# A change to a kernel

A Trainium2 kernel in raw Bass. Each change is traced through the code before it is run; then its result is given, and at the end why.

## The inputs

From the reference program:

~~~python
kernel_name = 'mk_flamingo_gated_d2_seqx_r4_af06a6'
~~~

The reference program's inputs, by name, type and shape:

~~~text
x: float32 [2, 1024, 256]
ctx_2048: float32 [2, 77, 512]
mask_BxS2_if0: int32 [2, 77]
g_xattn: float32 [2]
g_ffn: float32 [2]
L0_xattn_W_in: float32 [256, 256]
L0_xattn_b_in: float32 [256]
L0_xattn_g_res: float32 [256]
L0_xattn_g_init: float32 [512]
L0_ffn_Wr: float32 [256, 8]
L0_ffn_br: float32 [8]
L0_ffn_W1: float32 [8, 256, 1024]
L0_ffn_b1: float32 [8, 1024]
L0_ffn_W2: float32 [8, 1024, 256]
L0_ffn_b2: float32 [8, 256]
L1_xattn_w_qkv: float32 [768, 256]
L1_xattn_w_proj: float32 [256, 256]
L1_xattn_b_proj: float32 [256]
L1_ffn_gate_w: float32 [32, 256]
L1_ffn_w1: float32 [32, 256, 192]
L1_ffn_w3: float32 [32, 256, 192]
L1_ffn_w2: float32 [32, 192, 256]
L1_ffn_e_bias: float32 [32]
~~~

## The kernel

This version passes the check below. Parts that the changes do not touch are left out, as marked.

~~~python
from contextlib import ExitStack, contextmanager
import numpy as np
import concourse.bass as bass
from concourse import mybir
F32 = mybir.dt.float32
BF16 = mybir.dt.bfloat16
F16 = mybir.dt.float16
U32 = mybir.dt.uint32
I32 = mybir.dt.int32
ALU = mybir.AluOpType
ACT = mybir.ActivationFunctionType
AX = mybir.AxisListType
P = 128
B, S, D = 2, 1024, 256
DK = D // P
NTOK = B * S
NTILE = NTOK // P
TPB = S // P
CL, CD = 77, 512
HB = 512
# ... lines 21 to 24 left out
NT0 = (NTOK * K0 - E0) // P + E0
NT1 = (NTOK * K1 - E1) // P + E1
# ... lines 27 to 30 left out
KEYS = CL + S
# ... lines 32 to 53 left out
class Chain:
    def __init__(self, eng, sem, carrier=None):
        self.eng, self.sem, self.base, self.k, self.it, self.per, self.carrier = eng, sem, 0, 0, None, 0, carrier
    def __call__(self, ins):
        self.k += 1
        ins.then_inc(self.sem, 1)
        at = self.base + self.k
        self.eng.wait_ge(self.sem, at if self.it is None else self.it * self.per + at)
        if self.carrier is not None:
            self.eng.sem_inc(self.carrier, 1)
    @contextmanager
    def turns(self, it, per, times):
        self.base, self.k, self.it, self.per = self.base + self.k, 0, it, per
        yield
        assert self.k == per, (self.k, per)
        self.base, self.k, self.it = self.base + per * times, 0, None
def tile_loop(eng, n, ring, body):
# ... lines 71 to 73 left out
    with eng.Fori(1, 1 + turns) as t:
# ... lines 75 to 78 left out
def skewed(eng, turns, ahead, behind):
    ahead(0)
    with eng.Fori(0, turns - 1) as t:
# ... lines 82 to 84 left out
def moments(ch, nc, stats, n, mean, var, ve, tmp, eps):
    v = nc.vector
    v.tensor_tensor(tmp[0], stats[:, :, 1], stats[:, :, 4], ALU.add)
    v.tensor_tensor(tmp[1], stats[:, :, 1], stats[:, :, 4], ALU.subtract)
# ... lines 89 to 94 left out
def make_env(nc, ctx, a, out):
# ... lines 96 to 103 left out
    e.sem = new_semaphore
# ... lines 105 to 107 left out
    e.scr = sb("scratch", [P, NTILE * D])
# ... lines 109 to 135 left out
    e.ps = ctx.enter_context(nc.psum_tensor("ps", [P, 8, HB], F32))
    def dram(name, shape, dt=F32):
        return nc.dram_tensor(name, shape, dt, kind="Internal").ap()
    e.xn = [dram("xn0", [NTOK, D]), dram("xn1", [NTOK, D])]
    e.y = [dram("y0", [NTOK * K0 + P, D]), dram("y1", [NT1 * P, D])]
    e.qp = dram("q_parts", [3, D, NTOK], BF16)
    e.kp = dram("k_parts", [3, D, B, KEYS], BF16)
    def carve(off, shape, dt=F32, base=e.arena):
        n = int(np.prod(shape))
        words = n * (2 if dt in (BF16, F16) else 4) // 4
        v = base[:].rearrange("p a b -> p (a b)") if len(base.shape) == 3 else base[:]
        v = v[:, off // 4: off // 4 + words]
        if dt != F32:
            v = v.bitcast(dt)
        if len(shape) == 2:
            v = v.rearrange("p (a b) -> p a b", b=shape[1])
        if len(shape) == 3:
            v = v.rearrange("p (a b c) -> p a b c", b=shape[1], c=shape[2])
        if len(shape) == 4:
            v = v.rearrange("p (a b c d) -> p a b c d", b=shape[1], c=shape[2], d=shape[3])
        return v
    e.carve = carve
    e.w1 = carve(W1_0, [E0, DK, H0])
    e.w2 = carve(W2_0, [E0, HK0, D])
    e.w13 = carve(0, [E1, DK, 2 * I1])
    e.w2b = carve(W2_1, [E1, 2, D])
    o = e.b2_at = ARENA0_END
    e.b2bc = carve(o, [E0, D]); o += E0 * D * 4
    e.wqkv_at = o
    e.wqkvT = carve(o, [DK, 3 * D]); o += DK * 3 * D * 4
    e.ctx = carve(o, [B, CD])[0:CL]; o += B * CD * 4
    e.b1T = carve(o, [E0 * HK0]); o += E0 * HK0 * 4
    e.wr = carve(o, [DK, E0]); o += DK * E0 * 4
    e.br = carve(o, [E0]); o += E0 * 4
    e.free0 = o
    e.dep = carve(o, [B, D]); o += B * D * 4
    e.plug = carve(o, [NTOK], BF16); o += NTOK * 2
    e.winT = carve(o, [DK, D]); o += DK * D * 4
    e.free1 = o
    o = TOP
    e.wprojT = carve(o, [DK, D]); o += DK * D * 4
    e.bproj = carve(o, [D]); o += D * 4
    e.gateT = carve(o, [DK, E1])
    return e
def prepare(e):
    nc, a, ps = e.nc, e.a, e.ps
    sem = e.sem
# ... lines 183 to 190 left out
    room = [[e.arena, e.free1, TOP], [e.scr, 0, NTILE * D * 4], [e.small, 0, P * 4]]
    def buf(shape, dt=F32):
        size = int(np.prod(shape)) * (2 if dt == BF16 else 4)
        for part in room:
            if part[1] + size <= part[2]:
                part[1] += size
                return e.carve(part[1] - size, shape, dt, base=part[0])
        raise ValueError("no room for " + str(shape))
# ... lines 199 to 212 left out
    iota_t = e.xg[:].rearrange("p a b -> p (a b)")[0:CL, 0:S]
# ... lines 214 to 236 left out
    with nc.Block() as block:
        @block.sync
        def _(sp):
            def load(dst, src, loaded):
                sp.dma_start(dst, src, allow_slow_non_contiguous=True).then_inc(loaded, 16)
# ... lines 242 to 248 left out
            for dst, src in (
# ... lines 250 to 253 left out
            ):
                load(dst, src, win_in)
            load(wqkv, a["L1_xattn_w_qkv"].rearrange("(k p) d -> p k d", p=P), wqkv_in)
            for dst, src in (
# ... lines 258 to 265 left out
            ):
                load(dst, src, small_in)
# ... lines 268 to 272 left out
        def _(pool):
# ... lines 274 to 278 left out
            g.affine_select(out=tri, in_=tri, compare_op=ALU.is_ge, fill=0.0, base=0, pattern=[[1, CL]], channel_multiplier=-1)
            g.affine_select(out=earlier, in_=earlier, compare_op=ALU.is_gt, fill=0.0, base=0, pattern=[[-1, CL]], channel_multiplier=1)
            g.iota(iota_t, pattern=[[1, S]], base=0, channel_multiplier=0, allow_small_or_imprecise_dtypes=True)
# ... lines 282 to 284 left out
            g.affine_select(out=e.ident[:], in_=e.ident[:], compare_op=ALU.not_equal, fill=1.0, base=0, pattern=[[-1, P]], channel_multiplier=1).then_inc(ident_set, 1)
            for k, w in enumerate(decay):
                ch(g.affine_select(out=tdec, in_=tdec, compare_op=ALU.not_equal, fill=w, base=-k, pattern=[[1, CL]], channel_multiplier=-1))
# ... lines 288 to 292 left out
            g.affine_select(out=e.identb[:], in_=e.identb[:], compare_op=ALU.not_equal, fill=1.0, base=0, pattern=[[-1, P]], channel_multiplier=1)
            g.affine_select(out=e.not_earlier[:], in_=e.not_earlier[:], compare_op=ALU.is_gt, fill=-1.0, base=0, pattern=[[1, P]], channel_multiplier=-1)
            g.iota(e.iota[:], pattern=[[1, P]], base=0, channel_multiplier=0, allow_small_or_imprecise_dtypes=True)
            g.iota(e.iota_p[:], pattern=[[0, 1]], base=0, channel_multiplier=1, allow_small_or_imprecise_dtypes=True)
        @block.tensor
        def _(pe):
# ... lines 299 to 316 left out
            for b in range(B):
                pe.wait_ge(begun_ready, b + 1)
                for h in range(S // HB):
                    nc.tensor.matmul(ps[0:CL, CNTB + 2 * b + h, :], counts_bc[:, b, :], begun[:, b, h * HB:(h + 1) * HB], start=True, stop=True)
# ... lines 321 to 323 left out
        def _(act):
            def copies(first, end):
                for n in range(first, end):
                    rows, dst, scale = turn[n][1:]
                    act.wait_ge(tr_raw, n + 1)
                    if scale is None:
                        nc.scalar.activation(dst, ps[:, TRB + n % NTR, 0:rows], ACT.Copy).then_inc(tr_done, 1)
                    else:
                        nc.scalar.activation(dst, ps[:, TRB + n % NTR, 0:rows], ACT.Copy, scale=scale).then_inc(tr_done, 1)
# ... lines 333 to 347 left out
        def _(dve):
# ... lines 349 to 363 left out
            ch(v.tensor_scalar(wrap, bidx, 0.0, float(S), ALU.is_lt, ALU.mult))
# ... lines 365 to 397 left out
def depool_mixer(e):
    nc, ps, sem = e.nc, e.ps, e.sem
# ... lines 400 to 404 left out
    xn = e.carve(0, [U, D], base=e.scr)
    xT = e.carve(U * D * 4, [U, DK, P], base=e.scr)
    oh = e.carve(2 * U * D * 4, [U, P], base=e.scr)
    with nc.Block() as block:
        @block.vector
        def _(dve):
# ... lines 411 to 414 left out
            for b in range(B):
                ch(v.tensor_scalar(e.plug[0:CL, b * S:(b + 1) * S], ps[0:CL, CNTB + 2 * b:CNTB + 2 * b + 2, :].rearrange("p a b -> p (a b)"), -1.0, 0.0, ALU.add, ALU.max))
# ... lines 417 to 458 left out
        def _(act):
            def norm(t, u):
# ... lines 461 to 463 left out
                nc.scalar.activation(xn[:, u, :], e.x[:, i, :], ACT.Identity, scale=e.rstd[:, bass.ds(i, 1)], bias=e.shift[:, bass.ds(i, 1)]).then_inc(xn_ready, 1)
            def copy(t, u):
# ... lines 466 to 469 left out
                nc.scalar.activation(xT[:, u, :, :].rearrange("p k t -> p (k t)"), ps[:, u, 0:D], ACT.Copy).then_inc(xT_ready, 1)
# ... lines 471 to 481 left out
def router(e, layer):
    nc, ps, sem = e.nc, e.ps, e.sem
# ... lines 484 to 489 left out
    U, R = 4, 8
    stored = [sem(nm + f"xn_stored{r}") for r in range(R)]
    xn = e.carve(0, [R, D], base=e.scr)
    xT = e.carve(R * D * 4, [U, DK, P], base=e.scr)
    e.logits = e.carve(LOGITS_AT, [NTILE, ne], base=e.scr)
    with nc.Block() as block:
# ... lines 496 to 511 left out
        def _(act):
            def norm(i):
                if i >= R:
                    act.wait_ge(stored[i % R], 16)
                    act.wait_ge(xT_raw, i - R + 1)
                nc.scalar.activation(xn[:, i % R, :], e.x[:, i, :], ACT.Identity, scale=e.rstd[:, i:i + 1], bias=e.shift[:, i:i + 1]).then_inc(xn_ready, 1)
# ... lines 518 to 520 left out
            for i in range(NTILE + 2):
                if i < NTILE:
                    norm(i)
                if i >= 2:
# ... lines 525 to 527 left out
                    nc.scalar.activation(xT[:, (i - 2) % U, :, :].rearrange("p k t -> p (k t)"), ps[:, (i - 2) % U, 0:D], ACT.Copy).then_inc(xT_ready, 1)
        @block.sync
        def _(sp):
            for i in range(NTILE):
                sp.wait_ge(xn_ready, i + 1)
                sp.dma_start(e.xn[layer][i * P:(i + 1) * P, :], xn[:, i % R, :]).then_inc(stored[i % R], 16)
            for r in range(R):
                sp.wait_ge(stored[r], 16 * (NTILE // R))
# ... lines 536 to 553 left out
def route(e, layer):
    nc, ps, sem = e.nc, e.ps, e.sem
# ... lines 556 to 558 left out
    mask_ready, rank_raw, first_ready, first_raw, parts_ready = (sem(nm + n) for n in ("mask", "rank_raw", "first", "first_raw", "parts"))
    off_ready, row_ready, col_ready, pick_used, token_raw = (sem(nm + n) for n in ("off_ready", "row_ready", "col_ready", "pick_used", "token_raw"))
    ring = RING1 * D * 4
    free = [[e.scr, 0, LOGITS_AT], [e.scr, LOGITS_AT + NTILE * ne * 4, NTILE * D * 4], [e.xg, 0, ring], [e.ysb, 0, ring]]
    def buf(shape, dt=F32):
        size = int(np.prod(shape)) * (2 if dt in (BF16, F16) else 4)
        for part in free:
            if part[1] + size <= part[2]:
                part[1] += size
                return e.carve(part[1] - size, shape, dt, base=part[0])
        raise ValueError("no room for " + str(shape))
# ... lines 570 to 586 left out
    choice_rows = NTOK if layer == 0 else 0
# ... lines 588 to 600 left out
    with nc.Block() as block:
# ... lines 602 to 607 left out
        def _(pool):
            g_ = nc.gpsimd
            g_.iota(row1, pattern=[[P, NTILE], [choice_rows, kk]], base=1, channel_multiplier=1, allow_small_or_imprecise_dtypes=True)
            g_.iota(minus_row1, pattern=[[-P, NTILE], [-choice_rows, kk]], base=-1, channel_multiplier=-1, allow_small_or_imprecise_dtypes=True)
            g_.iota(spare, pattern=[[0, 1]], base=NTOK * kk + 1, channel_multiplier=1, allow_small_or_imprecise_dtypes=True).then_inc(pool_step, 1)
        @block.scalar
        def _(act):
# ... lines 615 to 617 left out
            else:
                nc.scalar.activation(sig, e.logits, ACT.Exp, scale=-1.0).then_inc(act_out, 1)
# ... lines 620 to 623 left out
            for t in range(TURNS):
# ... lines 625 to 629 left out
                for u in range(WA[t % 2]):
# ... lines 631 to 634 left out
                    nc.scalar.activation(row_is[t % 2][:, u, :], off[t % 2][:, u, :], ACT.Relu, bias=rf[:, q:q + 1], scale=mrf[:, q:q + 1]).then_inc(row_ready, 1)
        @block.vector
        def _(dve):
# ... lines 638 to 651 left out
            if layer == 0:
                ch(v.tensor_tensor(w, top[:, :, 0:kk], bc(top[:, :, 0], kk), ALU.subtract))
# ... lines 654 to 680 left out
            ch(v.tensor_tensor(start, upto, tiles, ALU.subtract))
# ... lines 682 to 714 left out
            v.tensor_scalar(e.token_u[:, 0:nt].bitcast(I32), row_i, NTOK - 1, None, ALU.bitwise_and)
# ... lines 716 to 774 left out
def experts0(e):
    nc, ps, sem = e.nc, e.ps, e.sem
# ... lines 777 to 781 left out
    xT = e.carve(0, [DK, P], base=e.scr)
    h = e.carve(DK * P * 4, [H0], base=e.scr)
    hT = e.carve(DK * P * 4 + H0 * 4, [HK0, P], base=e.scr)
    HH = H0 // HB
    HALF = HK0 // HH
    XB, HB0, TB, YB = 0, 1, 3, 5
    with nc.Block() as block:
        move_tiles(e, 0, block, gathered, tcol_ready, y_ready, y_stored)
        @block.tensor
        def _(pe):
# ... lines 792 to 805 left out
            def body(j, r, turn, first, last):
                ex = pe.value_load(e.expert[0:1, bass.ds(j, 1)], min_val=0, max_val=E0 - 1)
                pe.wait_ge(xT_ready, j + 1)
                for n in range(HH):
                    for k in range(DK):
                        ins = nc.tensor.matmul(ps[:, HB0 + n, :], xT[:, k, :], e.w1[:, ex, k, n * HB:(n + 1) * HB], start=(k == 0), stop=(k == DK - 1))
# ... lines 812 to 825 left out
        def _(act):
            def copy_x(j):
                act.wait_ge(x_turned, j + 1)
                nc.scalar.activation(xT.rearrange("p k t -> p (k t)"), ps[:, XB, 0:D], ACT.Copy).then_inc(xT_ready, 1)
            def body(j, r, turn, first, last):
                for n in range(HH):
                    act.wait_ge(h_raw, j * HH + n + 1)
                    nc.scalar.activation(h[:, n * HB:(n + 1) * HB], ps[:, HB0 + n, :], ACT.Copy).then_inc(h_copied, 1)
# ... lines 834 to 867 left out
def experts1(e):
    nc, ps, sem = e.nc, e.ps, e.sem
# ... lines 870 to 875 left out
    xT = e.carve(o, [2, DK, P], base=e.scr); o += 2 * DK * P * 4
    silu = e.carve(o, [2, I1], base=e.scr); o += 2 * I1 * 4
    act_in = e.carve(o, [2, I1], base=e.scr); o += 2 * I1 * 4
    aT = e.carve(o, [2, 2, P], base=e.scr)
# ... lines 880 to 884 left out
    with nc.Block() as block:
# ... lines 886 to 932 left out
        def _(act):
            def copy_x(j, r):
                act.wait_ge(x_turned, j + 1)
                nc.scalar.activation(xT[:, r % 2].rearrange("p k t -> p (k t)"), ps[:, XB + r % 2, 0:D], ACT.Copy).then_inc(xT_ready, 1)
            def copy_hidden(j, r):
# ... lines 938 to 940 left out
                nc.scalar.activation(aT[0:IH, r % 2].rearrange("p k t -> p (k t)"), ps[0:IH, TB + r % 2, 0:2 * P], ACT.Copy).then_inc(aT_ready, 1)
# ... lines 942 to 984 left out
                sp.wait_ge(y_ready, j + 1)
                sp.dma_start(e.y[1][bass.ds(j * P, P), :], e.ysb[:, r, :]).then_inc(y_stored[r], 16)
            tile_loop(sp, NT1, RING1, body)
            for r in range(RING1):
                sp.wait_ge(y_stored[r], 16 * ((NT1 - 1 - r) // RING1 + 1))
def combine(e, layer):
    nc, sem = e.nc, e.sem
    kk = (K0, K1)[layer]
    nm = f"co{layer}_"
    U = 4
    got = [sem(nm + f"got{u}") for u in range(U)]
    step, added, stored = sem(nm + "step"), sem(nm + "added"), sem(nm + "stored")
    yg = e.carve(0, [U, kk, D], base=e.scr)
    TURNS = NTILE // U
    loads = 16 if layer == 0 else 16 * kk
    last_layer = layer == 1
    with nc.Block() as block:
        if layer == 0:
            @block.sync
            def _(sp):
                y = e.y[0][0:NTOK * kk, :].rearrange("(k i p) d -> p i k d", k=kk, p=P)
                def load(t):
                    for u in range(U):
                        i = t * U + u
                        if not isinstance(t, int):
                            sp.wait_ge(added, i - (U - 1))
                        sp.dma_start(yg[:, u, :, :], y[:, i, :, :]).then_inc(got[u], 16)
                load(0)
                with sp.Fori(1, TURNS) as t:
                    load(t)
        else:
            @block.gpsimd
            def _(pool):
                for i in range(NTILE):
                    u = i % U
                    if i >= U:
                        pool.wait_ge(added, i - (U - 1))
                    for k in range(kk):
                        pool.indirect_dma_start(out=yg[:, u, k, :], out_offset=None, in_=e.y[1],
                                                in_offset=bass.IndirectOffsetOnAxis(ap=e.slot_u[:, i, k:k + 1], axis=0)).then_inc(got[u], 16)
        @block.vector
        def _(dve):
            v = nc.vector
            with dve.Fori(0, TURNS) as t:
                for pair in range(0, U, 2):
                    for k in range(kk):
                        for u in (pair, pair + 1):
                            i = t * U + u
                            if k == 0:
                                dve.wait_ge(got[u], t * loads + loads)
                            else:
                                dve.wait_ge(step, t * (U * (kk - 1)) + (pair * (kk - 1) + (k - 1) * 2 + (u - pair) + 1))
                            v.scalar_tensor_tensor(e.x[:, i, :], yg[:, u, k, :], e.gate[:, i, k:k + 1], e.x[:, i, :],
                                                   ALU.mult, ALU.add).then_inc(step if k < kk - 1 else added, 1)
                    if not last_layer:
                        for u in (pair, pair + 1):
                            i = t * U + u
                            dve.wait_ge(added, i + 1)
                            v.bn_stats(e.stats[:, i, :], e.x[:, i, :])
        if last_layer:
            @block.scalar
            def _(act):
                o = e.out.rearrange("b (t p) d -> p (b t) d", p=P)
                with act.Fori(0, NTILE) as i:
                    act.wait_ge(added, i + 1)
                    act.dma_start(o[:, i, :], e.x[:, i, :]).then_inc(stored, 16)
                act.wait_ge(stored, 16 * NTILE)
def attention_buffers(e):
    def place(start, end):
        at = [start]
        def buf(shape, dt=F32):
            got = e.carve(at[0], shape, dt)
            at[0] += int(np.prod(shape)) * (2 if dt in (BF16, F16) else 4)
            assert at[0] <= end, (at[0], end)
            return got
        return buf
    k_at = TOP - GH * (KEYS + 1) * 2
    assert k_at >= e.free0
    q_aug0 = place(e.b2_at, e.wqkv_at)([2, GH, HB], BF16)
    k_aug0 = place(k_at, TOP)([GH, KEYS + 1], BF16)
# ... lines 1065 to 1071 stand in the diff
    prob1 = buf([GH, HB])
    e.v_g = [buf([MT, GH, HD + 1]) for _ in range(2)]
    e.oT = buf([HB])
    buf = place(e.wqkv_at, k_at)
    e.prob = [buf([GH, HB]), prob1]
    e.mx = buf([2 * GH, TPB // 2, 3]).rearrange("p (c h) t k -> p c h t k", c=2); e.row_max = buf([GH, TPB // 2]); e.neg_all = buf([P], BF16); e.rest = buf([GH, TPB // 2]); e.negT = buf([P], BF16)
    e.neg = e.neg_all[:, 0:3 * GH * TPB // 2].rearrange("p (n h t) -> p n h t", n=3, h=GH)
    e.rec = buf([TPB // 2, GH])
    e.sums = buf([TPB // 2, GH, HD + 1])
    e.att = e.carve(0, [NTILE, D], base=e.scr)
def project_qkv(e):
    nc, ps, sem, a = e.nc, e.ps, e.sem, e.a
    step, var_ready, std_ready, shift_ready = (sem("qkv_" + n) for n in ("step", "var", "std", "shift"))
    xn_ready, xT_raw, xT_ready, v_raw, v_done = (sem("qkv_" + n) for n in ("xn_ready", "xT_raw", "xT_ready", "v_raw", "v_done"))
    unit_raw, part0, left1, part1, unit_done = (sem("qkv_" + n) for n in ("unit_raw", "part0", "left1", "part1", "unit_done"))
    stored = e.qkv_stored = [sem(f"qkv_stored{n}") for n in range(4)]
# ... lines 1088 to 1096 stand in the diff
    with nc.Block() as block:
        @block.gpsimd
        def _(pool):
            nc.gpsimd.memset(e.k_aug[0][QROWS:AROWS, :, :], 1.0).then_inc(ones_set, 1)
            pool.wait_ge(ones_set, 1)
            for ex in range(0, EARLY, 2):
                load_w13(e, pool, ex, e.w13_early, 2)
        @block.sync
# ... lines 1105 to 1117 stand in the diff
                    load_group(e, sp, 0, 0)
        @block.tensor
        def _(pe):
            for n in range(4):
                nc.tensor.transpose(ps[:, UB + n, 0:CL], e.ctx[:, n // DK, (n % DK) * P:(n % DK + 1) * P], e.ident[0:CL, 0:CL]).then_inc(unit_raw, 1)
            def turn(c):
                for u in range(U):
                    i = c * U + u
                    pe.wait_ge(xn_ready, i + 1)
                    if i >= 2:
                        pe.wait_ge(xT_ready, i - 1)
                    for k in range(DK):
                        last = nc.tensor.transpose(ps[:, XB + i % 2, k * P:(k + 1) * P], e.xn_a[:, u, k * P:(k + 1) * P], e.ident[:])
                    last.then_inc(xT_raw, 1)
            turn(0)
            for c in range(CH):
                if 0 < c < CH - 1:
                    turn(c + 1)
                for u in range(U):
                    i = c * U + u
                    pe.wait_ge(xT_ready, i + 1)
                    if i >= 2:
                        pe.wait_ge(v_done, i - 1)
                    for k in range(DK):
                        last = nc.tensor.matmul(ps[:, VB + i % 2, 0:D], e.xT_a[:, c % 2, k, u * P:(u + 1) * P], e.wqkvT[:, k, 2 * D:3 * D], start=(k == 0), stop=(k == DK - 1))
                    last.then_inc(v_raw, 1)
                if c == 0:
                    turn(1)
                for n in range(4):
                    pe.wait_ge(left1, c * 4 + n + 1)
                    for k in range(DK):
                        last = nc.tensor.matmul(ps[:, UB + n, :], e.wqkvT[:, k, n * P:(n + 1) * P], e.xT_a[:, c % 2, k, :], start=(k == 0), stop=(k == DK - 1))
                    last.then_inc(unit_raw, 1)
        @block.scalar
        def _(act):
            act.wait_ge(var_ready, 1)
            nc.scalar.activation(e.std[:], e.ve[:], ACT.Sqrt).then_inc(std_ready, 1)
            def norm(c):
                for u in range(U):
                    i = c * U + u
                    if c > 0:
                        act.wait_ge(xT_raw, i - U + 1)
                    nc.scalar.activation(e.xn_a[:, u, :], e.x[:, i, :], ACT.Identity, scale=e.rstd[:, i:i + 1], bias=e.shift[:, i:i + 1]).then_inc(xn_ready, 1)
            def copy(c):
                for u in range(U):
                    i = c * U + u
                    act.wait_ge(xT_raw, i + 1)
                    nc.scalar.activation(e.xT_a[:, c % 2, :, u * P:(u + 1) * P], ps[:, XB + i % 2, 0:D].rearrange("p (k t) -> p k t", k=DK), ACT.Copy).then_inc(xT_ready, 1)
            def first_parts(c, w):
# ... lines 1167 to 1179 stand in the diff
            first_parts(-1, CL)
            second_parts(-1, CL)
            norm(1)
            copy(1)
            for c in range(CH):
                if c + 2 < CH:
                    norm(c + 2)
                first_parts(c, HB)
                if c + 2 < CH:
                    copy(c + 2)
                second_parts(c, HB)
        @block.vector
        def _(dve):
            v = nc.vector
            ch = Chain(dve, step)
            moments(ch, nc, e.stats, D, e.mean[:], e.var[:], e.ve[:], [e.tmp[:, n, :] for n in range(4)], LN_EPS)
            v.engine_nop().then_inc(var_ready, 1)
            dve.wait_ge(std_ready, 1)
            ch(v.reciprocal(e.rstd[:], e.std[:]))
            v.scalar_tensor_tensor(e.shift[:], e.mean[:], -1.0, e.rstd[:], ALU.mult, ALU.mult).then_inc(shift_ready, 1)
            for b in range(B):
                v.tensor_copy(e.v_all[0:CL, b, 0, :], e.ctx[:, b, D:2 * D])
# ... lines 1202 to 1213 stand in the diff
                    dve.wait_ge(v_raw, i + 1)
                    v.tensor_copy(e.v_all[:, i // TPB, 1 + i % TPB, :], ps[:, VB + i % 2, 0:D]).then_inc(v_done, 1)
            values(0)
            left(-1, CL)
            third_parts(-1, CL)
            for c in range(CH):
                left(c, HB)
# ... lines 1221 to 1226 stand in the diff
    qv = e.qp.rearrange("c (g h r) t -> c g r h t", h=GH, r=HD)
    kv = e.kp.rearrange("c (g h r) b t -> c g r h b t", h=GH, r=HD)
    b, gg = batch_of(g)
    for n, (cq, ck) in enumerate(zip(QB, KB)):
        rows = slice(n * HD, (n + 1) * HD)
        sp.dma_start(e.q_aug[u][rows, 0, :, :], qv[cq, gg, :, :, bass.ds(b * S, HB)]).then_inc(e.loaded[u], 16)
        sp.dma_start(e.k_aug[u][rows, :, 0:KEYS], kv[ck, gg, :, :, b, :]).then_inc(e.loaded[u], 16)
    for n, cq in enumerate(QB):
        sp.dma_start(e.q_aug[u][n * HD:(n + 1) * HD, 1, :, :], qv[cq, gg, :, :, bass.ds(b * S + HB, HB)]).then_inc(e.q2_loaded[u], 16)
def load_w2(e, eng, ex):
    eng.dma_start(e.w2b[0:IH, ex, :, :], e.a["L1_ffn_w2"][ex].rearrange("(k p) d -> p k d", p=IH)).then_inc(e.w2_in, 16)
def load_w13(e, eng, ex, loaded, n=1):
    for at, name in ((0, "L1_ffn_w1"), (I1, "L1_ffn_w3")):
        eng.dma_start(e.w13[:, ex:ex + n, :, at:at + I1], e.a[name][ex:ex + n].rearrange("e (k p) i -> p e k i", p=P)).then_inc(loaded, 16)
STEPS = 2 * MT
HT = TPB // 2
MAXES = 2 * GH * HT
LATE, NEXT, AHEAD = 0, 1, 2
HALF_AT, PREV_AT = MT + 1, 1
INVERT = 3
SPREAD = (2, 3, 4, 4, 3, 4, 3, 4, 4, 3, 3, 4, 4, 3, 4, 4, 4, 4)
SPLIT_AT = {LATE: 5, NEXT: 14}
BEFORE = 3 * GH
SPREAD_FIRST = (3, 3, 3, 3, 4, 4) + (4,) * 12
SPLIT_AT_FIRST = {LATE: 6, NEXT: 14}
def attend(e):
    nc, ps, sem = e.nc, e.ps, e.sem
    loaded, q2_loaded = e.loaded, e.q2_loaded
    max_in = [sem(f"at_max_in{c}") for c in range(2)]
    v_ready, ones_set, psum_set = sem("at_v_ready"), sem("at_ones_set"), sem("at_psum_set")
    max_raw, max_done, misc_raw, misc_done = (sem("at_" + n) for n in ("max_raw", "max_done", "misc_raw", "misc_done"))
    rows_max, neg_ready, negT_ready = sem("at_rows_max"), sem("at_neg_ready"), sem("at_negT_ready")
    step, carrier = sem("at_step"), sem("at_carrier")
    s_raw, p_ready, pv_done = sem("at_s_raw"), sem("at_p_ready"), sem("at_pv_done")
    half_out, half_inverted, half_done = (sem("at_half_" + n) for n in ("out", "inverted", "done"))
    MAXB, NMAXB, SB, NSB, AB, MB = 0, 3, 3, 3, 6, 7
    PARTS = len(QB)
    TURN_FIRST = MAXES + BEFORE // 2 - 1
    PROLOGUE, PER_GROUP = HT + BEFORE // (2 * GH) + 1, TPB + 4
    def misc_before(g):
        if isinstance(g, int) and g == 0:
            return PROLOGUE
        return g * PER_GROUP + (HT + HT // 2)
    def maxima_before(g):
        if isinstance(g, int) and g == 0:
            return MAXES + BEFORE
        return g * (2 * MAXES) + (MAXES + MAXES // 2)
    def groups(eng, body):
        body(0, 0, True, False)
        with eng.Fori(0, (NGRP - 2) // 2) as t:
            for u in range(2):
                body(t * 2 + (1 + u), (1 + u) % 2, False, False)
        body(NGRP - 1, (NGRP - 1) % 2, False, True)
    def key_rows(mt):
        return (0, CL) if mt == 0 else (CL + (mt - 1) * P, P)
    def half(which, g, u):
        return (g, u, 1) if which == LATE else (g + 1, 1 - u, which - NEXT)
    def maxima_at(s, first, last):
        spread = SPREAD_FIRST if first else SPREAD
        late = MAXES - BEFORE if first else MAXES // 2
        for pos in range(sum(spread[:s]), sum(spread[:s + 1])):
            which = LATE if pos < late else NEXT if pos < late + MAXES else AHEAD
            if not (last and which != LATE):
                yield pos, which, pos + MAXES - late if which == LATE else pos - late - (which - NEXT) * MAXES
    def split_at(s, first, last):
        return [which for which, at in (SPLIT_AT_FIRST if first else SPLIT_AT).items() if at == s and not (last and which != LATE)]
    def odds_at(s, first, last):
        for which in split_at(s - 1, first, last):
            yield "turn", which, 0
        for pos, which, n in maxima_at(s, first, last):
            if n % (2 * GH) == 2 * GH - 1:
                yield "ctx", which, n // (2 * GH)
        if s == PREV_AT and not first:
            yield "half", 1, 0
        if s == HALF_AT:
            yield "half", 0, 0
    class Odds:
        def __init__(self):
            self.base, self.n = 0, 0
        def at(self, base):
            self.base, self.n = base, 0
        def next(self):
            self.n += 1
            return self.base + (self.n - 1)
    with nc.Block() as block:
        @block.sync
        def _(sp):
            def maxima(g, u, c):
                sp.wait_ge(negT_ready, g * 2 + (1 + c))
# ... lines 1316 to 1321 stand in the diff
            def body(g, u, first, last):
                if not last:
                    if not first:
                        sp.wait_ge(s_raw, g * (GH * STEPS))
                    load_group(e, sp, g + 1, 1 - u)
                maxima(g, u, 1)
                if not last:
                    maxima(g + 1, 1 - u, 0)
            groups(sp, body)
        @block.gpsimd
        def _(pool):
            g_ = nc.gpsimd
            ch = Chain(pool, step, carrier)
            for u in range(2):
                ch(g_.memset(e.v_g[u][:, :, :, HD:HD + 1], 1.0))
            ch(g_.memset(e.neg_all, 0.0))
            def values(g, u):
                b, gg = batch_of(g)
                cols = e.v_all[:, b, :, bass.ds(gg * (GH * HD), GH * HD)]
                g_.tensor_copy(e.v_g[u][0:CL, 0, :, 0:HD], cols[0:CL, 0, :].rearrange("p (h r) -> p h r", h=GH)).then_inc(v_ready, 1)
                for mt in range(1, MT):
                    pool.wait_ge(v_ready, g * MT + mt)
                    pool.sem_inc(carrier, 1)
                    g_.tensor_copy(e.v_g[u][:, mt, :, 0:HD], cols[:, mt, :].rearrange("p (h r) -> p h r", h=GH)).then_inc(v_ready, 1)
            def negate(g, c):
                pool.wait_ge(rows_max, g * 2 + (1 + c))
                pool.sem_inc(carrier, 1)
                ch(g_.tensor_scalar(e.rest, e.row_max, -1.0, None, ALU.mult))
                ch(g_.tensor_scalar(e.neg[:, 0], e.rest, 1.0, None, ALU.mult))
                ch(g_.tensor_tensor(e.rest, e.rest, e.neg[:, 0], ALU.subtract))
                ch(g_.tensor_scalar(e.neg[:, 1], e.rest, 1.0, None, ALU.mult))
                g_.tensor_tensor(e.neg[:, 2], e.rest, e.neg[:, 1], ALU.subtract).then_inc(neg_ready, 1)
            def normalise(b, gg, c, count):
                pool.wait_ge(half_inverted, count)
                pool.sem_inc(carrier, 1)
                for t in range(HT):
                    ins = g_.tensor_tensor(e.att[:, b * TPB + (c * HT + t), bass.ds(gg * (GH * HD), GH * HD)].rearrange("p (h r) -> p h r", h=GH),
                                           e.sums[:, t, :, 0:HD], e.rec[:, t, :].unsqueeze(2).broadcast_to([P, GH, HD]), ALU.mult)
                    if t < HT - 1:
                        ch(ins)
                ins.then_inc(half_done, 1)
            values(0, 0)
            for n in range(4):
                pool.wait_ge(e.qkv_stored[n], 16 * (NTOK // HB + 1))
            pool.wait_ge(v_ready, MT)
            g_.memset(e.k_aug[1][QROWS:AROWS, :, :], 1.0).then_inc(ones_set, 1)
            pool.wait_ge(ones_set, 1)
            negate(0, 0)
            def body(g, u, first, last):
                if not last:
                    if not first:
                        pool.wait_ge(pv_done, g * STEPS)
                        pool.sem_inc(carrier, 1)
                    values(g + 1, 1 - u)
                if not first:
                    normalise(*batch_of(g - 1), 1, g * 2)
                negate(g, 1)
                normalise(*batch_of(g), 0, g * 2 + 1)
                if not last:
                    negate(g + 1, 0)
            body(0, 0, True, False)
            with pool.Fori(0, (NGRP - 2) // 2) as t:
                with ch.turns(t, 2 * (2 * 4 + 2 * (HT - 1)), (NGRP - 2) // 2):
                    for u in range(2):
                        body(t * 2 + (1 + u), (1 + u) % 2, False, False)
            body(NGRP - 1, (NGRP - 1) % 2, False, True)
            normalise(*batch_of(NGRP - 1), 1, NGRP * 2)
        @block.tensor
        def _(pe):
            odds = Odds()
            def odd():
                n = odds.next()
                if not (isinstance(n, int) and n == 0):
                    pe.wait_ge(misc_done, n)
            def maximum(g, u, c, n, pos, before):
                th, k = divmod(n, 2)
                t, h = divmod(th, GH)
                if pos >= NMAXB:
                    pe.wait_ge(max_done, before + (pos - NMAXB + 1))
                elif pos == 0 and not (isinstance(before, int) and before == 0):
                    pe.wait_ge(max_done, before)
                nc.tensor.matmul(ps[:, MAXB + pos % NMAXB, :], e.q_aug[u][0:QROWS, c, h, t * P:(t + 1) * P],
                                 e.k_aug[u][0:QROWS, h, CL + k * HB:CL + (k + 1) * HB], start=True, stop=True).then_inc(max_raw, 1)
            def context_max(u, c, t):
                odd()
                for h in range(GH):
                    ins = nc.tensor.matmul(ps[:, MB, h * CL:(h + 1) * CL], e.q_aug[u][0:QROWS, c, h, t * P:(t + 1) * P],
                                           e.k_aug[u][0:QROWS, h, 0:CL], start=True, stop=True)
                ins.then_inc(misc_raw, 1)
            def turn_maxima(g, c):
                pe.wait_ge(neg_ready, g * 2 + (1 + c))
                odd()
                nc.tensor.transpose(ps[:, MB, 0:P // 2].bitcast(BF16), e.neg_all, e.identb[:]).then_inc(misc_raw, 1)
            def turn_half(count):
                pe.wait_ge(half_out, count)
                odd()
                for t in range(HT):
                    ins = nc.tensor.transpose(ps[:, MB, t * P:(t + 1) * P], e.oT[:, t * P:(t + 1) * P], e.ident[:])
                ins.then_inc(misc_raw, 1)
            def weigh(g, u, s):
                mt = s % MT
                k0, rows = key_rows(mt)
                pe.wait_ge(p_ready, g * (GH * STEPS) + GH * (s + 1))
                if mt == 0 and not (isinstance(g, int) and g == 0 and s == 0):
                    pe.wait_ge(half_out, g * 2 + s // MT)
                for h in range(GH):
                    ins = nc.tensor.matmul(ps[h * 32:h * 32 + HD + 1, AB, :], e.v_g[u][0:rows, mt, h, :], e.prob[s % 2][0:rows, h, :],
                                           start=(mt == 0), stop=(mt == MT - 1))
                ins.then_inc(pv_done, 1)
            def score(g, u, s, h):
                c, mt = divmod(s, MT)
                k0, rows = key_rows(mt)
                n = s * GH + h
                if not (isinstance(g, int) and g == 0 and n < NSB):
                    pe.wait_ge(p_ready, g * (GH * STEPS) + (n - NSB + 1))
                nc.tensor.matmul(ps[0:rows, SB + n % NSB, :], e.k_aug[u][0:AROWS, h, k0:k0 + rows],
                                 e.q_aug[u][0:AROWS, c, h, :], start=True, stop=True).then_inc(s_raw, 1)
            odds.at(0)
            pe.wait_ge(loaded[0], 16 * PARTS * 2)
            for pos in range(MAXES + BEFORE):
                c, n = divmod(pos, MAXES)
                if pos == MAXES:
                    pe.wait_ge(q2_loaded[0], 16 * PARTS)
                maximum(0, 0, c, n, pos, 0)
                if n % (2 * GH) == 2 * GH - 1:
                    context_max(0, c, n // (2 * GH))
                if pos == TURN_FIRST:
# ... lines 1449 to 1495 left out
        def _(act):
            odds = Odds()
            def out(count):
                act.wait_ge(pv_done, count * MT)
                nc.scalar.activation(e.oT, ps[:, AB, :], ACT.Copy).then_inc(half_out, 1)
            def turned(count):
# ... lines 1502 to 1505 left out
                nc.scalar.activation(e.sums, o[:, :, :, 0:HD + 1], ACT.Copy).then_inc(misc_done, 1)
# ... lines 1507 to 1531 left out
        def _(dve):
# ... lines 1533 to 1535 left out
            def maximum(c, n, pos, before):
                th, k = divmod(n, 2)
                t, h = divmod(th, GH)
# ... lines 1539 to 1543 left out
            def row_max(g, c):
                dve.wait_ge(max_done, g * (2 * MAXES) + (c + 1) * MAXES)
                dve.wait_ge(misc_done, odds.base + odds.n)
# ... lines 1547 to 1588 left out
            for pos in range(MAXES + BEFORE):
                c, n = divmod(pos, MAXES)
# ... lines 1591 to 1601 left out
def project_out(e):
    nc, ps, sem, a = e.nc, e.ps, e.sem, e.a
# ... lines 1604 to 1609 left out
    with nc.Block() as block:
# ... lines 1611 to 1643 left out
        def _(act):
            def copy(t):
                for u in range(U):
# ... lines 1647 to 1650 left out
                    nc.scalar.activation(aT[:, u, :, :].rearrange("p k t -> p (k t)"), ps[:, u, 0:D], ACT.Copy).then_inc(aT_ready, 1)
# ... lines 1652 to 1687 left out
def kernel(**inputs):
# ... lines 1689 to 1693 left out
    out = nc.dram_tensor("out", (B, S, D), F32, kind="ExternalOutput").ap()
    flamingo_block(nc, out, **aps)
    return run_bass_kernel_spmd(nc, [arrays], core_ids=[0]).results[0]["out"]
~~~

## The check

Each version is built for the chip and then run in the instruction-level simulator with its race detector on. The run must end, and the outputs must be finite and agree with the reference within bounds. A version can fail by a data race, a semaphore race, a deadlock, NaN or inf, wrong values, a read of memory that it has not written, or a refusal by the build. The simulator fills memory that was never written with NaN and refuses most reads of bytes that still belong to an earlier tile.

## Change 1, to the kernel above

~~~diff
--- before.py
+++ after.py
@@ -1065,7 +1065,7 @@
     v_at = ATT0 + B * MT * D * 4
     e.v_all = place(ATT0, v_at)([B, MT, D])
     buf = place(v_at, e.b2_at)
-    e.xn_a = buf([4, D]); e.xT_a = buf([2, DK, HB]); e.parts = buf([4, 3, HB], BF16); e.left = buf([4, HB])
+    e.xn_a = buf([4, D]); e.xT_a = buf([2, DK, HB]); e.parts = [buf([4, 3, HB], BF16), e.carve(0, [4, 3, HB], BF16, base=e.scr)]; e.left = buf([4, HB])
     buf = place(v_at, e.b2_at)
     e.q_aug = [q_aug0, buf([2, GH, HB], BF16)]
     e.k_aug = [k_aug0, buf([GH, KEYS + 1], BF16)]
@@ -1088,9 +1088,9 @@
     e.loaded = [sem(f"at_loaded{u}") for u in range(2)]
     e.q2_loaded = [sem(f"at_q2_loaded{u}") for u in range(2)]
     ones_set = sem("qkv_ones_set")
+    e.unit_done = unit_done
     U = 4
     CH = NTOK // HB
-    qp = e.qp.rearrange("c (k p) t -> k p c t", p=P)
     kp = e.kp.rearrange("c (k p) b t -> k p b c t", p=P)
     SCALE = (float(HD) ** -0.5, 1.0)
     XB, VB, UB = 0, 2, 4
@@ -1105,13 +1105,9 @@
         def _(sp):
             for n in range(4):
                 sp.wait_ge(unit_done, n + 1)
-                sp.dma_start(kp[n % DK, :, n // DK, :, 0:CL], e.parts[:, n, :, 0:CL]).then_inc(stored[n], 16)
-            for c in range(CH):
-                b, t0 = divmod(c * HB, S)
-                for n in range(4):
-                    sp.wait_ge(unit_done, (c + 1) * 4 + n + 1)
-                    dst = qp[n, :, :, c * HB:(c + 1) * HB] if n < DK else kp[n - DK, :, b, :, CL + t0:CL + t0 + HB]
-                    sp.dma_start(dst, e.parts[:, n, :, :]).then_inc(stored[n], 16)
+                sp.dma_start(kp[n % DK, :, n // DK, :, 0:CL], e.parts[1][:, n, :, 0:CL]).then_inc(stored[n], 16)
+            for c in range(CH - 1):
+                store_chunk(e, sp, c)
                 if c * HB == S:
                     for n in range(4):
                         sp.wait_ge(stored[n], 16 * (c + 1))
@@ -1167,13 +1163,13 @@
                 for n in range(4):
                     i = (c + 1) * 4 + n
                     act.wait_ge(unit_raw, i + 1)
-                    if c >= 0:
-                        act.wait_ge(stored[n], (c + 1) * 16)
-                    nc.scalar.activation(e.parts[:, n, 0, 0:w], ps[:, UB + n, 0:w], ACT.Copy, scale=SCALE[n // DK] if c >= 0 else 1.0).then_inc(part0, 1)
+                    if c > 0:
+                        act.wait_ge(stored[n], c * 16)
+                    nc.scalar.activation(e.parts[c % 2][:, n, 0, 0:w], ps[:, UB + n, 0:w], ACT.Copy, scale=SCALE[n // DK] if c >= 0 else 1.0).then_inc(part0, 1)
             def second_parts(c, w):
                 for n in range(4):
                     act.wait_ge(left1, (c + 1) * 4 + n + 1)
-                    nc.scalar.activation(e.parts[:, n, 1, 0:w], e.left[:, n, 0:w], ACT.Copy).then_inc(part1, 1)
+                    nc.scalar.activation(e.parts[c % 2][:, n, 1, 0:w], e.left[:, n, 0:w], ACT.Copy).then_inc(part1, 1)
             act.wait_ge(shift_ready, 1)
             norm(0)
             copy(0)
@@ -1202,12 +1198,14 @@
             def left(c, w):
                 for n in range(4):
                     dve.wait_ge(part0, (c + 1) * 4 + n + 1)
-                    v.scalar_tensor_tensor(e.left[:, n, 0:w], ps[:, UB + n, 0:w], SCALE[n // DK] if c >= 0 else 1.0, e.parts[:, n, 0, 0:w],
+                    if c >= 0:
+                        dve.wait_ge(unit_done, c * 4 + n + 1)
+                    v.scalar_tensor_tensor(e.left[:, n, 0:w], ps[:, UB + n, 0:w], SCALE[n // DK] if c >= 0 else 1.0, e.parts[c % 2][:, n, 0, 0:w],
                                            ALU.mult, ALU.subtract).then_inc(left1, 1)
             def third_parts(c, w):
                 for n in range(4):
                     dve.wait_ge(part1, (c + 1) * 4 + n + 1)
-                    v.tensor_tensor(e.parts[:, n, 2, 0:w], e.left[:, n, 0:w], e.parts[:, n, 1, 0:w], ALU.subtract).then_inc(unit_done, 1)
+                    v.tensor_tensor(e.parts[c % 2][:, n, 2, 0:w], e.left[:, n, 0:w], e.parts[c % 2][:, n, 1, 0:w], ALU.subtract).then_inc(unit_done, 1)
             def values(c):
                 for u in range(U):
                     i = c * U + u
@@ -1221,6 +1219,14 @@
                 if c + 1 < CH:
                     values(c + 1)
                 third_parts(c, HB)
+def store_chunk(e, sp, c):
+    qp = e.qp.rearrange("c (k p) t -> k p c t", p=P)
+    kp = e.kp.rearrange("c (k p) b t -> k p b c t", p=P)
+    b, t0 = divmod(c * HB, S)
+    for n in range(4):
+        sp.wait_ge(e.unit_done, (c + 1) * 4 + n + 1)
+        dst = qp[n, :, :, c * HB:(c + 1) * HB] if n < DK else kp[n - DK, :, b, :, CL + t0:CL + t0 + HB]
+        sp.dma_start(dst, e.parts[c % 2][:, n, :, :]).then_inc(e.qkv_stored[n], 16)
 def batch_of(g):
     return g // (NGRP // B), g % (NGRP // B)
 def load_group(e, sp, g, u):
@@ -1316,6 +1322,7 @@
                 for n in range(3):
                     sp.dma_start(e.q_aug[u][QROWS + n:QROWS + n + 1, c].rearrange("o h (t n) -> o (h t) n", n=P),
                                  e.negT[n * GH * HT:(n + 1) * GH * HT, :]).then_inc(max_in[c], 16)
+            store_chunk(e, sp, NTOK // HB - 1)
             for n in range(4):
                 sp.wait_ge(e.qkv_stored[n], 16 * (NTOK // HB + 1))
             maxima(0, 0, 0)
~~~

### Trace

1. Hunks in the diff's order.
 - `attention_buffers`: `e.parts` becomes a list of two [4, 3, HB] BF16 buffers. Slot 0 stays in the arena and slot 1 is at byte 0 of `e.scr`.
 - `project_qkv` head: `e.unit_done` is exported and the local `qp` goes away.
 - Sync: the CL stores read slot 1, and chunks 0 to CH-2 are stored through `store_chunk`.
 - Scalar: `first_parts` writes slot c % 2 and waits `stored[n]` at c*16 for c > 0. `second_parts` is indexed by slot.
 - Vector: `left` gains a wait on `unit_done`. `left` and `third_parts` are indexed by slot.
 - `store_chunk` is new. In `attend`, SP issues the last chunk's store before its wait for 80.

2. Sizes and names. One slot is 4*3*512*2 = 12288 bytes. `e.scr` holds NTILE*D*4 = 16*256*4 = 16384 bytes, so slot 1 fits. `carve` accepts the two-dimensional `e.scr` and bitcasts to BF16. The arena layout is unchanged: slot 0 stays at v_at+12288. `e.qkv_stored`, `e.unit_done` and `e.parts` are all set before `store_chunk` runs. The DMA operands are [128, 3, 77] or [128, 3, 512] on both sides, with SBUF partitions in dim 0. Legal.

3. Slot parity. c = -1 gives -1 % 2 = 1, so the context columns use slot 1. c = 0 uses slot 0, c = 1 slot 1, c = 2 slot 0, c = 3 slot 1. Every reader and writer uses c % 2, and the CL store names `e.parts[1]`. The parity agrees.

4. Can `left(c)` overwrite `e.left` while chunk c-1 still uses it? Its readers are the scalar copy in `second_parts(c-1)` and the vector subtraction in `third_parts(c-1)`. The latter waits `part1` and increments `unit_done` to c*4+n+1. The new `dve.wait_ge(unit_done, c * 4 + n + 1)` asks for exactly that: 1 for c = 0, n = 0, and 16 for c = 3, n = 3. The vector order is `third_parts(-1)`, `left(0)`, `values(1)`, `third_parts(0)`, `left(1)`, so the producer always comes earlier on the queue. No overwrite and no cycle.

5. PSUM banks UB+n. PE rewrites a bank only after `pe.wait_ge(left1, c * 4 + n + 1)`. Vector reads it after `part0`, so the scalar read of the bank is over, and the `left1` increment closes both reads. This is independent of the slots.

6. Does slot 1 collide with `e.att`, also at byte 0 of `e.scr`? Chunk 3's store reads slot 1 inside `attend`. Pool writes `e.att` only in `normalise`, after `pool.wait_ge(e.qkv_stored[n], 16 * (NTOK // HB + 1))`. That is 80 for each n. The increments per semaphore are CL 16 plus four chunks at 16, total 80, so nothing less than all of them meets it. `e.att` is safe. `store_chunk(e, sp, 3)` waits `unit_done` 17 to 20 and the total is 4 + 16 = 20, so it does not hang.

7. Slot 0 against attend's buffers. Chunk 2's store may still be in flight at attend's start. The Pool memsets of `k_aug[1]` come after 80. The exact place of `v_g` depends on constants in omitted lines, but slot 0 keeps the bytes that chunk 3's store formerly occupied in flight at the same moment. SP's loads of group 1 follow its wait for 80.

8. When may scalar reuse a slot? `if c > 0: act.wait_ge(stored[n], c * 16)`. For c = 1 the value is 16, meant as the CL store having read slot 1. For c = 2 it is 32, meant as chunk 0's store. For c = 3 it is 48, meant as chunk 1's store. The totals are the right ones if the stores finish one after another.

9. Can two stores on one `stored[n]` be in flight together? Take n = 0. SP issues the CL store after `unit_done` ≥ 1 and chunk 0's store after `unit_done` ≥ 5. Between them SP has no wait on `stored[0]`. Does anything behind `unit_done` = 5 wait for the CL store? `third_parts(0)` needs `part1`, which needs `left1`, which needs `part0` of chunk 0. `first_parts(0)` now skips the stored wait, since c > 0 is false. Nothing does. Both DMAs can be in flight, each adding 16 increments to `stored[0]`.

10. The old code waited `stored[n]` ≥ (c+1)*16 in `first_parts(c)`, so chunk 0's values could not exist before the CL store had completed. Each semaphore then had one DMA in flight at most. The change removes that serialisation and keeps the single semaphore per n.

11. Consequence for `first_parts(1)`, which waits for 16. The Trainium skill's DMA page says the up to 16 engines post their increments independently, and that with two DMAs in flight on one semaphore the wait can pass before the first has fully landed. It asks for one semaphore per in-flight slot. Twelve increments from the CL store plus four from chunk 0's store make 16. Scalar would then overwrite columns 0..76 of slot 1, part 0, still being read by the CL store. The shared SP queue does not make the first 16 increments those of the CL store.

12. Middle trip: c = 2 waits for 32. Chunk 0's store and chunk 1's store can both be outstanding, since chunk 1's values waited only for 16. The same mixture can meet 32. For c = 3 the pair is chunks 1 and 2 at 48.

13. The sync wait after chunk 2: `sp.wait_ge(stored[n], 16 * (c + 1))` is 48. It protects `load_group(e, sp, 0, 0)`, which reads batch 0 of `e.qp` and `e.kp`, written by CL and chunks 0 and 1. Formerly 48 had been reached before chunk 2's store was issued. Now chunk 2's store has just been issued and chunk 1's may be open, so chunk 2's increments can fill the count. The load could read DRAM that chunk 1 has not landed in.

14. Does any other wait restore the order? The vector's new `unit_done` wait concerns compute only, and PE waits `left1`. Neither touches `stored`. So the intermediate waits at 16, 32 and 48 are ambiguous; only 80 is complete.

15. Weighing. Sizes, parity, `e.left`, PSUM and the handoff to `attend` close. The fault is `stored[n]` shared by stores from both slots. Its first ambiguous wait is 16 in `first_parts(1)`, followed by the one at 32 in `first_parts(2)` and those at 48, one of them before `load_group`. The memory races in steps 11 and 13 are consequences of it. Simulated values may well be right, since the totals are right when stores finish in order, so the race detector is the likely reporter. The forecast is a semaphore race, with a data-race report as the nearest alternative.

Verdict before the run: it fails with a semaphore race (chance of passing: 18 in 100).

### Result

The version failed with a semaphore race.

~~~text
SemaphoreRace: Activation (I-4523) waits for semaphore $118 qkv_stored0 >= 16, which can be met by SP (I-4201) (incremented it to 16) and also by SP (I-4209) (incremented it to 32): on hardware the wait may pass after either.
~~~

## Trying a fix

Step 11 found it: Activation's wait `qkv_stored0 >= 16` in `first_parts(1)` can be met by increments of the CL store (SP I-4201) or chunk 0's (I-4209). Each slot needs its own semaphore per n; steps 12 and 13's waits, at 32 and 48, need the same.

~~~diff
--- before.py
+++ after.py
@@ -1085,5 +1085,5 @@
     xn_ready, xT_raw, xT_ready, v_raw, v_done = (sem("qkv_" + n) for n in ("xn_ready", "xT_raw", "xT_ready", "v_raw", "v_done"))
     unit_raw, part0, left1, part1, unit_done = (sem("qkv_" + n) for n in ("unit_raw", "part0", "left1", "part1", "unit_done"))
-    stored = e.qkv_stored = [sem(f"qkv_stored{n}") for n in range(4)]
+    stored = e.qkv_stored = [sem(f"qkv_stored{n}") for n in range(8)]
     e.loaded = [sem(f"at_loaded{u}") for u in range(2)]
     e.q2_loaded = [sem(f"at_q2_loaded{u}") for u in range(2)]
@@ -1106,10 +1106,10 @@
             for n in range(4):
                 sp.wait_ge(unit_done, n + 1)
-                sp.dma_start(kp[n % DK, :, n // DK, :, 0:CL], e.parts[1][:, n, :, 0:CL]).then_inc(stored[n], 16)
+                sp.dma_start(kp[n % DK, :, n // DK, :, 0:CL], e.parts[1][:, n, :, 0:CL]).then_inc(stored[4 + n], 16)
             for c in range(CH - 1):
                 store_chunk(e, sp, c)
                 if c * HB == S:
-                    for n in range(4):
-                        sp.wait_ge(stored[n], 16 * (c + 1))
+                    for n in range(8):
+                        sp.wait_ge(stored[n], 16 * (c // 2 + n // 4))
                     load_group(e, sp, 0, 0)
         @block.tensor
@@ -1165,5 +1165,5 @@
                     act.wait_ge(unit_raw, i + 1)
                     if c > 0:
-                        act.wait_ge(stored[n], c * 16)
+                        act.wait_ge(stored[(c % 2) * 4 + n], 16 * ((c + 1) // 2))
                     nc.scalar.activation(e.parts[c % 2][:, n, 0, 0:w], ps[:, UB + n, 0:w], ACT.Copy, scale=SCALE[n // DK] if c >= 0 else 1.0).then_inc(part0, 1)
             def second_parts(c, w):
@@ -1227,5 +1227,5 @@
         sp.wait_ge(e.unit_done, (c + 1) * 4 + n + 1)
         dst = qp[n, :, :, c * HB:(c + 1) * HB] if n < DK else kp[n - DK, :, b, :, CL + t0:CL + t0 + HB]
-        sp.dma_start(dst, e.parts[c % 2][:, n, :, :]).then_inc(e.qkv_stored[n], 16)
+        sp.dma_start(dst, e.parts[c % 2][:, n, :, :]).then_inc(e.qkv_stored[(c % 2) * 4 + n], 16)
 def batch_of(g):
     return g // (NGRP // B), g % (NGRP // B)
@@ -1324,6 +1324,6 @@
                                  e.negT[n * GH * HT:(n + 1) * GH * HT, :]).then_inc(max_in[c], 16)
             store_chunk(e, sp, NTOK // HB - 1)
-            for n in range(4):
-                sp.wait_ge(e.qkv_stored[n], 16 * (NTOK // HB + 1))
+            for n in range(8):
+                sp.wait_ge(e.qkv_stored[n], 16 * (NTOK // HB // 2 + n // 4))
             maxima(0, 0, 0)
             def body(g, u, first, last):
@@ -1369,6 +1369,6 @@
                 ins.then_inc(half_done, 1)
             values(0, 0)
-            for n in range(4):
-                pool.wait_ge(e.qkv_stored[n], 16 * (NTOK // HB + 1))
+            for n in range(8):
+                pool.wait_ge(e.qkv_stored[n], 16 * (NTOK // HB // 2 + n // 4))
             pool.wait_ge(v_ready, MT)
             g_.memset(e.k_aug[1][QROWS:AROWS, :, :], 1.0).then_inc(ones_set, 1)
~~~

Slot 0 counts 16 and 32; slot 1 counts 16, 32 and 48. `first_parts` waits 16, 16 and 32 for c = 1, 2, 3, so each store is ordered after its slot's previous one. The wait before `load_group` is covered: chunk 2's increments follow chunk 0's. The final waits equal the totals. The risks are four more semaphores within the limit, a left-out use of `qkv_stored`, or a hidden race between slot bytes and later buffers; a pass is likely. Chance of passing: 86 in 100.

The patched version passed the check.

The pass confirms that the message is gone and that the new counts hang nothing; the patched version was not run on a chip. The patch cures the fault: each slot has its own four semaphores, and the overlap of the two slots stays. It gives up four semaphores. The `load_group` wait for 16 on `stored[0]` to `stored[3]` adds no order, since `first_parts(2)` waits for it before chunk 2's store. No run tested the hunks separately.

## Why change 1 failed

The rule, from the Trainium skill's DMA page: when two DMAs in flight share a semaphore, increments of the later one can fill the count that is meant for the earlier one, so a wait for that count may pass before the earlier one has fully landed. Before the change, `act.wait_ge(stored[n], (c + 1) * 16)` came ahead of each chunk's values, so the earlier store had completed.

A chip could be harmed: the 16 increments may be a mixture, and scalar would overwrite bytes the context store still reads. That was not run.

The trace in hindsight. The forecast of a semaphore race was right. Steps 9 to 11 decided it and hold: no wait between the context store's completion and chunk 0's store, the wait that was lost, and the mixture 12 + 4 = 16. Step 7 rests on left-out constants for the place of `v_g`.

The message settles the wait at 16 only. The waits at 32 and 48 (steps 12 and 13) were not reported, but the code supports both. In the patched version the wait before `load_group` is for 16 on slot 0 and 32 on slot 1. Chunk 2's store also increments slot 0, which is safe because its increments are ordered after chunk 0's, the ones counted.

To carry over. When a DMA staging buffer is doubled and its reuse wait moved back one turn, check each wait for less than the total: every increment that it does not count must be ordered after the wait or after the increments that it counts. One semaphore per slot gives this where each store from a slot is ordered after the slot's previous store has completed, as the reuse wait in `first_parts` does here.
